# A change to a kernel

A Trainium2 kernel in raw Bass for eight cores. Each change is traced through the code before it is run; then its result is given, and at the end why.

## The inputs

The reference program's inputs, by name, type and shape, before any split over the cores:

~~~text
L0_attn_hidden_states: float32 [8, 2048, 2048]
L0_attn_Wq: float32 [2048, 2048]
L0_attn_Wk: float32 [2048, 2048]
L0_attn_Wv: float32 [2048, 2048]
L0_attn_Wo: float32 [2048, 2048]
L0_ffn_gate_w: float32 [32, 2048]
L0_ffn_Rg: float32 [128, 2048]
L0_ffn_Ru: float32 [128, 2048]
L0_ffn_Rd: float32 [128, 1408]
L0_ffn_Ug: float32 [32, 128, 128]
L0_ffn_Cg: float32 [32, 1408, 128]
L0_ffn_Uu: float32 [32, 128, 128]
L0_ffn_Cu: float32 [32, 1408, 128]
L0_ffn_Ud: float32 [32, 128, 128]
L0_ffn_Cd: float32 [32, 2048, 128]
L0_ffn_s_Rg: float32 [128, 2048]
L0_ffn_s_Ug: float32 [128, 128]
L0_ffn_s_Cg: float32 [2816, 128]
L0_ffn_s_Ru: float32 [128, 2048]
L0_ffn_s_Uu: float32 [128, 128]
L0_ffn_s_Cu: float32 [2816, 128]
L0_ffn_s_Rd: float32 [128, 2816]
L0_ffn_s_Ud: float32 [128, 128]
L0_ffn_s_Cd: float32 [2048, 128]
~~~

## The kernel

This version passes the check below. Parts that the changes do not touch are left out, as marked.

~~~python
import numpy as np
from contextlib import ExitStack
import concourse.bass as bass
import concourse.mybir as mybir
from concourse.bass_utils import run_bass_kernel_spmd
F32 = mybir.dt.float32
BF16 = mybir.dt.bfloat16
U32 = mybir.dt.uint32
AF = mybir.ActivationFunctionType
ALU = mybir.AluOpType
AX = mybir.AxisListType
B, S, H = 8, 2048, 2048
NH, HD = 32, 64
NHC = 16
E, I, R = 32, 1408, 128
NIC = 11
SI, NSC = 2816, 22
QT, NQT = 512, 4
EXPCAP = float(2 ** 30)
NT = 16
MT = 256
NM = 63
NLANE, PERLANE = 4, 16
XW = 260
XW2 = XW // 2
NOWHERE = 1 << 20
def _prep_inputs(ins):
    T = lambda a: np.ascontiguousarray(np.asarray(a).T.astype(np.float32, copy=False))
    d = {}
    d["WqT"] = T(ins["L0_attn_Wq"]); d["WkT"] = T(ins["L0_attn_Wk"])
    d["WvT"] = T(ins["L0_attn_Wv"]); d["WoT"] = T(ins["L0_attn_Wo"])
    d["rowT"] = np.ascontiguousarray(np.concatenate(
        [T(ins["L0_ffn_Rg"]), T(ins["L0_ffn_Ru"]), T(ins["L0_ffn_gate_w"])], axis=1))
    d["RdT"] = T(ins["L0_ffn_Rd"])
    tp = lambda a: np.transpose(np.asarray(a).astype(np.float32, copy=False), (0, 2, 1))
    d["U3T"] = np.ascontiguousarray(np.concatenate(
        [tp(ins["L0_ffn_Ug"]), tp(ins["L0_ffn_Uu"]), tp(ins["L0_ffn_Ud"])], axis=2)).reshape(E * R, 3 * R)
    d["CguT"] = np.ascontiguousarray(np.concatenate(
        [tp(ins["L0_ffn_Cg"]), tp(ins["L0_ffn_Cu"])], axis=2)).reshape(E * R, 2 * I)
    d["CdT"] = np.ascontiguousarray(tp(ins["L0_ffn_Cd"])).reshape(E * R, H)
    d["sRgT"] = T(ins["L0_ffn_s_Rg"]); d["sRuT"] = T(ins["L0_ffn_s_Ru"])
    d["sU3T"] = np.ascontiguousarray(np.concatenate(
        [T(ins["L0_ffn_s_Ug"]), T(ins["L0_ffn_s_Uu"]), T(ins["L0_ffn_s_Ud"])], axis=1))
    d["sCgT"] = T(ins["L0_ffn_s_Cg"]); d["sCuT"] = T(ins["L0_ffn_s_Cu"])
    d["sRdT"] = T(ins["L0_ffn_s_Rd"]); d["sCdT"] = T(ins["L0_ffn_s_Cd"])
    tri = np.tril(np.ones((128, 128), np.float32))
    d["c_trineg"] = -tri
    d["c_compneg"] = tri - 1.0
    d["c_before"] = np.triu(np.ones((128, 128), np.float32), 1)
    d["c_ones"] = np.ones((128, 128), np.float32)
    d["c_ident"] = np.eye(128, dtype=np.float32)
    key = 2 * np.arange(128)[:, None, None] + np.arange(2)[None, :, None]
    d["c_cap"] = np.where(key < np.arange(256)[None, None, :], EXPCAP, 0.0).astype(np.float32).reshape(128, 512)
    rows = lambda a: np.ascontiguousarray(np.broadcast_to(np.asarray(a, np.float32).reshape(1, -1), (128, np.size(a))))
    e = np.arange(E)
    d["c_iota"] = rows(e)
    d["c_tile"] = rows(np.arange(64))
    d["c_thr"] = rows(MT * np.arange(8))
    d["c_upto"] = rows((e[None, :] <= e[:, None]).astype(np.float32))
    p = np.arange(128)
    m = np.arange(NT)
    d["c_dst"] = np.ascontiguousarray((np.arange(4)[None, None, :] * S + m[None, :, None] * 128
                                       + p[:, None, None]).astype(np.float32).reshape(128, 64))
    col = np.zeros((128, 3), np.float32)
    col[:, 0] = p
    col[1:, 1] = E * R
    col[:, 2] = 4 * S + p
    d["c_col"] = col
    return d
DRAM_SHAPES = {
# ... lines 71 to 76 left out
    "c_ident": [128, 128], "c_cap": [128, 512], "c_iota": [128, E], "c_tile": [128, 64], "c_thr": [128, 8],
    "c_upto": [128, E * E], "c_dst": [128, 64], "c_col": [128, 3],
}
NCHUNK = 8
def attention_plan():
    groups = [(hp, qt, g, 256 if g == 2 * qt + 1 else 0)
              for hp in range(NHC) for qt in range(NQT) for g in range(2 * qt + 1, -1, -1)]
    per = len(groups) // NHC
    slots, done = {}, {}
    for hp in range(1, NHC):
        for n in range(4 * NCHUNK):
            c, part = divmod(n, 4)
            s = n * 55 // 32
            slots[(hp - 1) * per + s // 3, s % 3] = (hp, c, part)
            if part == 3:
                done[(hp - 1) * per + s // 3, s % 3] = hp * NCHUNK + c
    return groups, slots, done
GAP = 8
def feed_forward_plan():
# ... lines 96 to 99 left out
            t += GAP
        start[u] = t
        t += NSC if u[0] == "S" else 6
    end = t + 20
    at = {}
    def put(t, place, item):
        at.setdefault(t, {}).setdefault(place, []).append(item)
    for u in units:
# ... lines 108 to 130 left out
    first = start["M", 2]
    for n in range(64 * 16 // 4):
        put(first + n * 4 // 3, 4, ("V", n // 4, n % 4))
    order, ring = [("low", 0, 0, 0, p) for p in range(4)] + [("ranks",)], 0
    order += [("low", 1, 0, 1, p) for p in range(4)] + [("ring", 0, "zg", ("S", 0), 0), ("ring", 1, "zu", ("S", 0), 0)]
    ring = 2
    for t in range(end):
# ... lines 138 to 144 left out
def by_vector(kind, unit, i):
    if kind in ("x", "zd"):
        return True
    return kind == "y" and (i % 2 == 1 if unit[0] == "S" else i in (2, 6))
def build_program():
    nc = bass.Bass("TRN2", target_bir_lowering=False)
    dx = nc.dram_tensor("x", [S, H], F32, kind="ExternalInput").ap()
    dout = nc.dram_tensor("out", [S, H], F32, kind="ExternalOutput").ap()
    dr = {k: nc.dram_tensor(k, shp, F32, kind="ExternalInput").ap() for k, shp in DRAM_SHAPES.items()}
    d_xs = nc.dram_tensor("scr_slots", [64 * MT, XW2], U32, kind="Internal").ap()
    d_y = nc.dram_tensor("scr_y", [4 * S + 128, H], F32, kind="Internal").ap()
    d_v = nc.dram_tensor("scr_v", [S, H], BF16, kind="Internal").ap()
    zp0 = nc.alloc_psum_tensor("zp0", [128, 1024], F32)
    pL = nc.alloc_psum_tensor("pL", [128, 1024], F32)
    po = nc.alloc_psum_tensor("po", [128, 512], F32)
    pq = nc.alloc_psum_tensor("pq", [128, 512], F32)
    zp1 = nc.alloc_psum_tensor("zp1", [128, 1024], F32)
    bank = [zp0.ap()[:, 0:512], zp0.ap()[:, 512:1024], pL.ap()[:, 0:512], pL.ap()[:, 512:1024], po.ap(), pq.ap(),
            zp1.ap()[:, 0:512], zp1.ap()[:, 512:1024]]
# ... lines 164 to 167 left out
    G_BANK, U_BANK, V_BANK, D_BANK, RING = (0, 1), (2, 3), 4, 5, (6, 7)
    def sb(name, shape, dtype, scope=None):
        if scope is None:
            return nc.alloc_sbuf_tensor(name, shape, dtype)
        return scope.enter_context(nc.sbuf_tensor(name, shape, dtype))
    t_tri = sb("tri", [128, 128], BF16)
    t_comp = sb("comp", [128, 128], BF16)
    t_idb = sb("idb", [128, 128], BF16)
    t_cap = sb("cap", [128, 512], BF16)
    s_wo123 = ExitStack()
    t_wo = [None] + [sb(f"wo{i}", [128, NHC * QT], BF16, s_wo123) for i in range(1, 4)]
    s_wo123.close()
    s_x = ExitStack()
    t_xnF = sb("xnF", [128, NHC * S], BF16, s_x)
    s_ff = ExitStack()
    t_before = sb("before", [128, 128], BF16, s_ff)
# ... lines 184 to 187 left out
    t_dst = sb("dst", [128, 64], F32, s_ff)
# ... lines 189 to 193 left out
    t_w4 = sb("w4", [128, 64], F32, s_ff)
    t_pos = sb("pos", [128, 64], U32, s_ff)
    t_widx = sb("widx", [128, 64], U32, s_ff)
    t_rows = sb("rows", [128, NT * 2 * XW2], U32, s_ff)
    t_xt = [sb(f"xt{i}", [128, 2 * XW2], U32, s_ff) for i in range(6)]
    t_zin = sb("zin", [128, 512], BF16, s_ff)
    t_zz = [sb(f"zz{i}", [128, 1024], BF16, s_ff) for i in range(2)]
# ... lines 201 to 204 left out
    s_zr = ExitStack()
    t_zrow = [sb(f"zrow{i}", [128, 4 * XW2], U32, s_zr) for i in range(2)]
    s_zr.close()
    t_yst = [sb(f"yst{i}", [128, H], F32, s_ff) for i in range(2)]
    t_vst = [sb(f"vst{i}", [128, 512], BF16, s_ff) for i in range(3)]
    s_wv = ExitStack()
    t_wv = [sb(f"wv{i}", [128, NHC * 512], BF16, s_wv) for i in range(2)]
# ... lines 212 to 224 left out
    t_rw = sb("rw", [128, NHC * 288], BF16, s_p)
# ... lines 226 to 239 left out
    t_same = sb("same", [128, 64], F32, s_d)
# ... lines 241 to 244 left out
    t_sum = sb("sum", [128, 2 * NT], F32, s_d)
# ... lines 246 to 252 left out
    s_ff.close()
    s_at = ExitStack()
    t_oF = sb("oF", [128, NHC * S], BF16, s_at)
    t_wo[0] = sb("wo0", [128, NHC * QT], BF16, s_at)
    s_a2 = ExitStack()
    t_w = [sb(n, [128, NHC * 128], BF16, s_a2) for n in ("wq", "wk")]
    t_q = [sb(f"q{i}", [128, S], BF16, s_a2) for i in range(2)]
    t_k = [sb(f"k{i}", [128, S], BF16, s_a2) for i in range(2)]
    t_vtok = [sb(f"vtok{i}", [128, NHC * 128], BF16, s_a2) for i in range(2)]
    t_e = [[sb(f"e{i}{h}", [128, 2 * QT], BF16, s_a2) for h in "AB"] for i in range(3)]
    t_sp = [sb(f"sp{i}", [128, 2 * QT], BF16, s_a2) for i in range(3)]
    t_y = [sb(f"y{i}", [128, 2 * QT], BF16, s_a2) for i in range(2)]
    s_a2.close()
    t_ost = [sb(f"ost{i}", [128, H], F32, s_at) for i in range(3)]
    s_at.close()
    s_x.close()
    sem = nc.alloc_semaphore
    s_const = sem("const_loaded")
    s_rw = sem("row_weights_loaded")
    s_xl = [sem(f"x_loaded{i}") for i in range(3)]
    s_shw = sem("shared_weights_loaded")
    s_init = sem("slots_initialised")
    s_scat = [sem(f"rows_scattered{i}") for i in range(2)]
# ... lines 276 to 278 left out
    s_wcd = [sem(f"cd_loaded{i}") for i in range(NLANE)]
    s_wv = [sem(f"wv_loaded{i}") for i in range(2)]
    s_yst = [sem(f"y_stored{i}") for i in range(2)]
    s_ysc = [sem(f"y_scattered{i}") for i in range(2)]
    s_vst = [sem(f"v_stored{i}") for i in range(3)]
    s_w = [sem(f"w{n}_loaded") for n in "qk"]
    s_vt = [sem(f"vtok_loaded{i}") for i in range(2)]
# ... lines 286 to 288 left out
    s_zero = sem("zero_rows_ready")
# ... lines 290 to 320 left out
    s_dn = sem("down_filled")
    s_gud = sem("gu_used")
    s_rds = sem("rds_ready")
    s_vf = sem("v_filled")
    s_ve = sem("v_copied")
    s_pf = sem("chunk_filled")
    s_pe_ = sem("chunk_copied")
# ... lines 328 to 332 left out
    s_spu = sem("sp_used")
    s_tri = sem("suffix_ready")
# ... lines 335 to 338 left out
    s_of = sem("proj_filled")
    s_oev = sem("proj_copied_by_vector")
    s_oea = sem("proj_copied_by_scalar")
    NCONST = 12 * 16
    NSHARED = 8 * 16
    groups, slots, done = attention_plan()
    K = len(groups)
    PER = K // NHC
    start, order = feed_forward_plan()
    UNITS = [("S", tt) for tt in range(4)] + [("M", i) for i in range(NM)]
    NSTEP = {u: NSC if u[0] == "S" else 6 for u in UNITS}
    step0, n = {}, 0
    for u in UNITS:
        step0[u] = n
# ... lines 353 to 356 left out
    for item in order:
# ... lines 358 to 363 left out
    def evicted(n):
        who, before = ring[n]
        return (s_ringv, s_ringa)[who], before + 1
    def unit_before(u):
        i = UNITS.index(u)
        return UNITS[i - 1] if i else None
    def ordinal(u):
        return UNITS.index(u)
    def lane(i):
        return i % NLANE, i // NLANE
    def width(u, s):
        return 512 if u[0] == "S" or s < 5 else 256
    def ring_fill(pe, n):
        if n >= 2:
            pe.wait_ge(*evicted(n - 2))
    def feed_forward_done(eng):
        eng.wait_ge(s_ve, 64)
        eng.wait_ge(s_rds, len(UNITS))
        for n in (max(ring) - 1, max(ring)):
            eng.wait_ge(*evicted(n))
        for i in range(2):
            eng.wait_ge(s_yst[i], 16 * 8)
            eng.wait_ge(s_ysc[i], 16 * NM)
        for i in range(3):
            eng.wait_ge(s_vst[i], 16 * len(range(i, 64, 3)))
    def tensor_program(pe):
        pe.wait_ge(s_const, NCONST)
        for m in range(NT + 1):
            if m < NT:
                xn = t_xn[m % 2]
# ... lines 394 to 412 left out
                                   t_rw[:, hc * 288:(hc + 1) * 288],
                                   start=(hc == 0), stop=True, skip_group_check=(hc != 0))
                mm.then_inc(s_row, 1)
        pe.wait_ge(s_shw, NSHARED)
        for item in order:
            if item[0] == "low":
                _, n, tt, i, part = item
# ... lines 420 to 440 left out
            elif item[0] == "gate":
# ... lines 442 to 460 left out
                W = zg.shape[1]
# ... lines 462 to 474 left out
            elif item[0] == "down":
# ... lines 476 to 478 left out
                W = 512 if u[0] == "S" else 256
# ... lines 480 to 484 left out
                    first = s == 0 and c == 0
                    mm = pe.matmul(bank[D_BANK][:, 0:W], wd[:, (c0 + c) * 128:(c0 + c + 1) * 128],
                                   t_gu[n % 4][:, c * W:(c + 1) * W], start=first, stop=True, skip_group_check=not first)
                if s == NSTEP[u] - 1:
                    mm.then_inc(s_dn, 1)
                    pe.wait_ge(s_dn, o + 1)
                    pe.nop().then_inc(s_gud, 1)
                else:
                    mm.then_inc(s_gud, 1)
            elif item[0] == "ring":
                _, n, kind, u, i = item
                b = RING[n % 2]
# ... lines 497 to 516 left out
                elif kind == "zd":
                    pe.wait_ge(s_rds, o + 1)
                    ud = t_su3 if u[0] == "S" else t_u3[lane(u[1])[0]]
                    W = 512 if u[0] == "S" else 256
# ... lines 521 to 532 left out
            elif item[0] == "V":
# ... lines 534 to 544 left out
                                   start=(hc == 0), stop=True, skip_group_check=(hc != 0))
                if part == 3:
                    mm.then_inc(s_vf, 1)
        def piece(hp, c, part):
            n = hp * NCHUNK + c
            i, nt = divmod(c, 4)
            if part == 0:
                if n:
                    pe.wait_ge(s_pe_, n)
                if nt == 0:
                    pe.wait_ge(s_w[i], 16 * (hp + 1))
            for hc in range(4 * part, 4 * part + 4):
                mm = pe.matmul(bank[5], t_w[i][:, hc * 128:(hc + 1) * 128],
                               t_xnF[:, hc * S + nt * QT: hc * S + (nt + 1) * QT],
                               start=(hc == 0), stop=True, skip_group_check=(hc != 0))
            if part == 3:
                mm.then_inc(s_pf, 1)
        def z(k):
            hp, qt, g, c0 = groups[k]
            par = hp % 2
            if qt == 0 and g == 1:
                pe.wait_ge(s_pe_, NCHUNK * (hp + 1))
            if k:
                pe.wait_ge(s_eB, k)
            for ab in range(2):
                for hs in range(2):
                    p0 = 64 * hs
                    mm = pe.matmul(zpair[hs][:, 512 * ab + c0:512 * ab + QT],
                                   t_k[par][p0:p0 + 64, g * 256 + ab * 128:g * 256 + ab * 128 + 128],
                                   t_q[par][p0:p0 + 64, qt * QT + c0:(qt + 1) * QT], start=True, stop=True)
            mm.then_inc(s_z, 1)
        def suffix(k):
            hp, qt, g, c0 = groups[k]
            pe.wait_ge(s_n, k + 1)
            sp = t_sp[k % 3]
            for hs in range(2):
                mm = pe.matmul(bank_L[hs][:, c0:QT], t_tri[:], sp[:, 512 * hs + c0:512 * hs + QT],
                               start=c0 > 0, stop=True, skip_group_check=c0 == 0)
            mm.then_inc(s_tri, 1)
        def carry(k):
            hp, qt, g, c0 = groups[k]
            pe.wait_ge(s_y2, k + 1)
            sp = t_sp[k % 3]
            for hs in range(2):
                mm = pe.matmul(bank_L[hs][:, c0:QT], t_comp[:], sp[:, 512 * hs + c0:512 * hs + QT],
                               start=False, stop=True, skip_group_check=True)
            mm.then_inc(s_spu, 1)
        def out(k):
            hp, qt, g, c0 = groups[k]
            par, tile = hp % 2, hp * NQT + qt
            pe.wait_ge(s_att, k + 1)
            if qt == 0 and g == 1:
                pe.wait_ge(s_vt[par], 32 * (hp // 2 + 1))
            if g == 2 * qt + 1 and tile:
                pe.wait_ge(s_oc, tile)
            for hs in range(2):
                for ab in range(2):
                    v = t_vtok[par][:, g * 256 + ab * 128 + 64 * hs:g * 256 + ab * 128 + 64 * hs + 64]
                    fresh = c0 > 0 and ab == 0
                    mm = pe.matmul(bank[4][64 * hs:64 * hs + 64, c0:QT], v,
                                   t_e[k % 3][hs][:, 512 * ab + c0:512 * ab + QT],
                                   start=fresh, stop=True, skip_group_check=not fresh)
            mm.then_inc(s_o, 1)
        feed_forward_done(pe)
        for c in range(NCHUNK):
            for part in range(4):
                piece(0, c, part)
        z(0)
        for k in range(K + 1):
            if k + 1 < K:
# ... lines 615 to 622 left out
                out(k - 1)
            if k < K:
                suffix(k)
                if groups[k][2] == 0:
                    pe.wait_ge(s_tri, k + 1)
                    pe.nop().then_inc(s_spu, 1)
            if (k, 2) in slots:
                piece(*slots[k, 2])
        pe.wait_ge(s_oc, NHC * NQT)
# ... lines 632 to 643 left out
                               start=(hc == 0), stop=True, skip_group_check=(hc != 0))
            mm.then_inc(s_of, 1)
    def scalar_program(act):
        act.wait_ge(s_const, NCONST)
        for m in range(NT + 2):
            if m < NT:
                st = t_st[m % 2]
# ... lines 651 to 663 left out
            if m >= 2:
                r = m - 2
                act.wait_ge(s_rowv, r + 1)
                act.activation(t_rows[:].bitcast(BF16).rearrange("p (m k w) -> p m k w", m=NT, k=2)[:, r, :, 0:256],
                               bank[2 + r % 2][:, 0:256].unsqueeze(1).to_broadcast([128, 2, 256]),
                               AF.Copy).then_inc(s_rowa, 1)
        act.wait_ge(s_dl, 1)
        act.activation(t_ex[:], t_dl[:], AF.Exp).then_inc(s_ex, 1)
        for item in order:
            if item[0] == "low" and item[4] == 3:
                _, n, tt, i, part = item
                act.wait_ge(s_low, n + 1)
# ... lines 676 to 678 left out
            elif item[0] == "gate":
                _, t, u, s = item
                n = step0[u] + s
                W = width(u, s)
# ... lines 683 to 695 left out
                    act.activation(dst, bank[b], AF.Copy).then_inc(s_ringa, 1)
                else:
                    copy_y(act, u, i, b, s_ringa)
        def evict(n):
            hp, c = divmod(n, NCHUNK)
            act.wait_ge(s_pf, n + 1)
            if c < 4:
                act.activation(t_q[hp % 2][:, c * QT:(c + 1) * QT], bank[5], AF.Copy, scale=0.125).then_inc(s_pe_, 1)
            else:
                act.activation(t_k[hp % 2][:, (c - 4) * QT:(c - 3) * QT].rearrange("p (g t n) -> p g t n", g=2, t=2),
                               bank[5].rearrange("p (g n t) -> p g t n", g=2, t=2), AF.Copy).then_inc(s_pe_, 1)
        def e_of(k, hs):
            c0 = groups[k][3]
            act.wait_ge(s_z, k + 1)
            if k >= 3:
                act.wait_ge(s_o, k - 2)
            act.activation(t_e[k % 3][hs][:].rearrange("p (t q) -> p t q", t=2)[:, :, c0:],
                           zpair[hs].rearrange("p (t q) -> p t q", t=2)[:, :, c0:],
                           AF.Exp).then_inc((s_eA, s_eB)[hs], 1)
        def ln_of(k):
            c0 = groups[k][3]
            sp = t_sp[k % 3][:].rearrange("p (t q) -> p t q", t=2)[:, :, c0:]
            act.wait_ge(s_t, 2 * k + 2)
            act.activation(sp, sp, AF.Ln, bias=1.0).then_inc(s_n, 1)
        def y_of(k):
            c0 = groups[k][3]
            act.wait_ge(s_tri, k + 1)
            if k >= 2:
                act.wait_ge(s_att, k - 1)
            act.activation(t_y[k % 2][:].rearrange("p (t q) -> p t q", t=2)[:, :, c0:],
                           pair_L.rearrange("p (t q) -> p t q", t=2)[:, :, c0:], AF.Exp).then_inc(s_y2, 1)
        for c in range(NCHUNK):
            evict(c)
        e_of(0, 0)
        e_of(0, 1)
        for k in range(K):
# ... lines 732 to 743 left out
        for n in range(0, 64, 2):
# ... lines 745 to 748 left out
            act.activation(t_ost[tc % 3][:, ft * QT:(ft + 1) * QT], bank[n % 4], AF.Copy).then_inc(s_oea, 1)
    def y_rows(u, i):
        return 4 * u[1] + i // 4 if u[0] == "S" else 16 + 2 * u[1] + i // 4
    def y_stored(n):
        return (s_yst[n % 2], 16 * (n // 2 + 1)) if n < 16 else (s_ysc[n % 2], 16 * ((n - 16) // 2 + 1))
    def copy_y(eng, u, i, b, done_sem):
        n = y_rows(u, i)
        slot = n % 2
        if n >= 2:
            eng.wait_ge(*y_stored(n - 2))
        else:
            eng.wait_ge(s_init, 32 * 16)
        dst = t_yst[slot][:, (i % 4) * 512:(i % 4) * 512 + 512]
        if u[0] == "M":
            wt = t_xt[u[1] % 6][:].bitcast(F32)[:, (i // 4) * XW2 + 129:(i // 4) * XW2 + 130]
        if done_sem is s_ringa:
            if u[0] == "S":
                eng.activation(dst, bank[b], AF.Copy).then_inc(s_ringa, 1)
            else:
                eng.activation(dst, bank[b], AF.Copy, scale=wt).then_inc(s_ringa, 1)
        elif u[0] == "S":
            eng.tensor_copy(dst, bank[b]).then_inc(s_ringv, 1)
        else:
            eng.tensor_scalar(dst, bank[b], wt, None, op0=ALU.mult).then_inc(s_ringv, 1)
    def vector_program(v):
        n = 0
        v.wait_ge(s_const, NCONST)
        def stats(m, n):
            xb, st6, st = t_x[m % 3], t_st6[m % 2], t_st[m % 2]
            v.wait_ge(s_xl[m % 3], 16 * (m // 3 + 1))
            if m >= 2:
                v.wait_ge(s_norm, m - 1)
            for q in range(4):
                ins = v.bn_stats(st6[:, 6 * q:6 * q + 6], xb[:, q * 512:(q + 1) * 512])
            ins.then_inc(s_vec, 1); n += 1
            v.wait_ge(s_vec, n)
            v.bn_aggr(st[:, 0:2], st6[:]).then_inc(s_vec, 1); n += 1
            v.wait_ge(s_vec, n)
            v.tensor_scalar(st[:, 2:3], st[:, 1:2], 1e-5, None, op0=ALU.add).then_inc(s_var, 1)
            return n
# ... lines 789 to 809 left out
                            t_lg[:, r * E:(r + 1) * E]).then_inc(s_vec, 1); n += 1
        top3 = t_top[:].rearrange("p (m c) -> p m c", m=NT)
        mk = lambda a: a[:].rearrange("p (m k) -> p m k", m=NT)
        v.wait_ge(s_norm, NT)
        v.wait_ge(s_trB, NT)
        v.wait_ge(s_row, NT)
        v.wait_ge(s_vec, n)
# ... lines 817 to 872 left out
        v.wait_ge(s_vec, n)
        v.tensor_reduce(t_ej[:], big3(64, E), axis=AX.X, op=ALU.add).then_inc(s_vec, 1); n += 1
        v.wait_ge(s_vec, n)
        la = lambda a: a[:].rearrange("p (l r) -> p l r", l=NLANE)
        v.tensor_tensor(la(t_same)[:, :, 1:], la(t_ej)[:, :, 1:], la(t_ej)[:, :, 0:PERLANE - 1], op=ALU.is_equal)
        v.memset(la(t_same)[:, :, 0:1], 0.0)
        v.tensor_scalar(t_wi[:], t_ej[:], float(E - 1), float(R), op0=ALU.min, op1=ALU.mult).then_inc(s_vec, 1); n += 1
# ... lines 880 to 885 left out
        for item in order:
            if item[0] == "gate":
                _, t, u, s = item
                k = step0[u] + s
                W = width(u, s)
                v.wait_ge(s_g, k + 1)
                v.wait_ge(s_up, k + 1)
                if k >= 4:
                    v.wait_ge(s_gud, k - 3)
                v.tensor_tensor(t_gu[k % 4][:, 0:W], t_g[k % 4][:, 0:W], bank[U_BANK[k % 2]][:, 0:W],
                                op=ALU.mult).then_inc(s_gu, 1)
            elif item[0] == "down" and item[3] == NSTEP[item[2]] - 1:
                _, t, u, s = item
                o = ordinal(u)
                W = 512 if u[0] == "S" else 256
# ... lines 901 to 904 left out
            elif item[0] == "ring" and by_vector(*item[2:]):
# ... lines 906 to 913 left out
                elif kind == "zd":
                    W = 512 if u[0] == "S" else 256
# ... lines 916 to 927 left out
        def weigh(k, hs, n):
# ... lines 929 to 941 left out
            v.scalar_tensor_tensor(e[:, 1, c0:QT], e[:, 0, c0:QT], 1.0, e[:, 1, c0:QT],
                                   op0=ALU.add, op1=ALU.mult).then_inc(s_vec, 1); n += 1
            if k >= 3 and hs == 0:
                v.wait_ge(s_spu, k - 2)
            v.wait_ge(s_vec, n)
            v.tensor_tensor(t_sp[k % 3][:, 512 * hs + c0:512 * hs + QT], e[:, 0, c0:QT], e[:, 1, c0:QT],
                            op=ALU.add).then_inc(s_t, 1)
            return n
        def att(k):
            c0 = groups[k][3]
            v.wait_ge(s_y2, k + 1)
            for hs in range(2):
                e = t_e[k % 3][hs][:].rearrange("p (t q) -> p t q", t=2)[:, :, c0:]
                y = t_y[k % 2][:, 512 * hs + c0:512 * hs + QT].unsqueeze(1).to_broadcast([128, 2, QT - c0])
                ins = v.tensor_tensor(e, e, y, op=ALU.mult)
            ins.then_inc(s_att, 1)
        def close(k):
            hp, qt, g, c0 = groups[k]
            v.wait_ge(s_o, k + 1)
            v.tensor_copy(t_oF[:, hp * S + qt * QT: hp * S + (qt + 1) * QT], bank[4]).then_inc(s_oc, 1)
# ... lines 962 to 977 left out
            v.tensor_copy(t_ost[tc % 3][:, ft * QT:(ft + 1) * QT], bank[m % 4]).then_inc(s_oev, 1)
    def gpsimd_program(g):
        last_weight_row, last_slot, last_y_row = g.to_reg(E * R - 1), g.to_reg(64 * MT - 1), g.to_reg(4 * S + 127)
        for dst, src in ((t_tri, "c_trineg"), (t_comp, "c_compneg"), (t_idb, "c_ident"), (t_cap, "c_cap"),
                         (t_before, "c_before"), (t_ones, "c_ones"), (t_iota, "c_iota"), (t_tile, "c_tile"),
                         (t_thr, "c_thr"), (t_upto, "c_upto"), (t_dst, "c_dst"), (t_col, "c_col")):
            g.dma_start(dst[:], dr[src]).then_inc(s_const, 16)
        g.dma_start(t_rw[:].rearrange("p (c f) -> p c f", c=NHC),
                    dr["rowT"].rearrange("(c p) f -> p c f", c=NHC)).then_inc(s_rw, 16)
        for i in range(2):
            g.memset(t_zrow[i][:], 0).then_inc(s_zero, 1)
        g.wait_ge(s_zero, 2)
        for i in range(2):
            g.memset(t_zrow[i][:].rearrange("p (r w) -> p r w", r=4)[:, :, 128:129], NOWHERE).then_inc(s_zero, 1)
        g.wait_ge(s_zero, 4)
        g.wait_ge(s_const, NCONST)
        g.tensor_copy(t_zrow[0][:, 128:129], t_col[:, 2:3]).then_inc(s_zero, 1)
        for i, name in enumerate(("sRgT", "sRuT")):
            g.dma_start(t_srgu[i][:].rearrange("p (c f) -> p c f", c=NHC),
# ... lines 997 to 1005 left out
        def gather(dst, table, i, done_sem):
            la, r = lane(i)
            j = la * PERLANE + r
            g.indirect_dma_start(out=dst[la][:], out_offset=None, in_=dr[table],
                                 in_offset=bass.IndirectOffsetOnAxis(ap=t_widx[:, j:j + 1], axis=0),
                                 bounds_check=last_weight_row, oob_is_err=False).then_inc(done_sem[la], 16)
        def scatter(k, m):
            g.indirect_dma_start(out=d_xs, out_offset=bass.IndirectOffsetOnAxis(ap=t_pos[:, 4 * m + k:4 * m + k + 1], axis=0),
                                 in_=t_rows[:, (2 * m + k % 2) * XW2:(2 * m + k % 2 + 1) * XW2], in_offset=None,
                                 bounds_check=last_slot, oob_is_err=False).then_inc(s_scat[k % 2], 16)
# ... lines 1016 to 1039 left out
        for item in order:
# ... lines 1041 to 1051 left out
            if item[0] == "ring" and item[3][0] == "M" and item[2] == "y" and item[4] % 4 == 3:
                _, n, kind, u, i = item
                half = i // 4
                slot = y_rows(u, i) % 2
                for q in range(4 * half, 4 * half + 4):
                    g.wait_ge(*evicted(ring_at["y", u, q]))
                idx = t_xt[u[1] % 6][:, half * XW2 + 128:half * XW2 + 129]
# ... lines 1059 to 1063 left out
            if item[0] == "V" and item[2] == 3 and item[1] in (15, 31):
                g.wait_ge(s_vf, item[1] + 1)
                load_wv(g, item[1] // 16 + 2)
        feed_forward_done(g)
        passes = [dx] + [d_y[k * S:(k + 1) * S, :] for k in range(4)]
        nacc = 0
        for hp in range(NHC):
            for i, name in enumerate(("WqT", "WkT")):
                if hp:
                    g.wait_ge(s_pf, (hp - 1) * NCHUNK + 4 * i + 4)
                g.dma_start(t_w[i][:].rearrange("p (c f) -> p c f", c=NHC),
                            dr[name][:, hp * 128:(hp + 1) * 128].rearrange("(c p) f -> p c f", c=NHC)
                            ).then_inc(s_w[i], 16)
            for _ in range(5):
                a, r = divmod(nacc, NT)
                if r == 0 and a:
# ... lines 1080 to 1093 left out
            g.dma_start(dout[tc * 128:(tc + 1) * 128, :], t_ost[tc % 3][:], accum_op=ALU.add).then_inc(s_ost[tc % 3], 16)
        for i in range(3):
            g.wait_ge(s_ost[i], 16 * len(range(i, NT, 3)))
    def load_wv(g, ft):
        g.dma_start(t_wv[ft % 2][:].rearrange("p (c f) -> p c f", c=NHC),
                    dr["WvT"][:, ft * 512:(ft + 1) * 512].rearrange("(c p) f -> p c f", c=NHC)).then_inc(s_wv[ft % 2], 16)
    def load_wo(g, ft):
        g.dma_start(t_wo[ft][:].rearrange("p (c f) -> p c f", c=NHC),
                    dr["WoT"][:, ft * 512:(ft + 1) * 512].rearrange("(c p) f -> p c f", c=NHC)).then_inc(s_wo[ft], 16)
    def sync_program(sp):
        for m in range(NT):
            if m >= 3:
                sp.wait_ge(s_norm, m - 2)
            sp.dma_start(t_x[m % 3][:], dx[m * 128:(m + 1) * 128, :]).then_inc(s_xl[m % 3], 16)
        sp.wait_ge(s_zero, 5)
        for i in range(32):
            sp.dma_start(d_xs.rearrange("(p r) w -> p r w", p=128)[:, 4 * i:4 * i + 4, :],
                         t_zrow[0 if i == 0 else 1][:].rearrange("p (r w) -> p r w", r=4)).then_inc(s_init, 16)
        def load_slots(i):
            la, r = lane(i)
            j = la * PERLANE + r
            if i >= 6:
                for q in (3, 7):
                    sp.wait_ge(*y_stored(y_rows(("M", i - 6), q)))
            sp.dma_start(t_xt[i % 6][:].rearrange("p (h w) -> p h w", h=2),
                         d_xs[j * MT:(j + 1) * MT, :].rearrange("(h p) w -> p h w", h=2)).then_inc(s_xt[i % 6], 16)
        for item in order:
            if item[0] == "ring" and item[3][0] == "S" and item[2] == "y" and item[4] % 4 == 3:
                _, n, kind, u, i = item
                slot = y_rows(u, i) % 2
                for q in range(i - 3, i + 1):
                    sp.wait_ge(*evicted(ring_at["y", u, q]))
                r0 = u[1] * QT + (i // 4) * 128
                sp.dma_start(dout[r0:r0 + 128, :], t_yst[slot][:]).then_inc(s_yst[slot], 16)
# ... lines 1128 to 1142 left out
        for hp in range(NHC):
# ... lines 1144 to 1151 left out
        def _(e):
            tensor_program(e)
        @block.scalar
        def _(e):
            scalar_program(e)
        @block.vector
        def _(e):
            vector_program(e)
        @block.gpsimd
        def _(e):
            gpsimd_program(e)
        @block.sync
        def _(e):
            sync_program(e)
    return nc
def kernel(**inputs):
    x = np.asarray(inputs["L0_attn_hidden_states"], dtype=np.float32)
    host = _prep_inputs(inputs)
    nc = build_program()
    in_maps = []
    for c in range(8):
        m = {"x": np.ascontiguousarray(x[c])}
        m.update(host)
        in_maps.append(m)
    res_ = run_bass_kernel_spmd(nc, in_maps, core_ids=list(range(8)))
    return np.stack([res_.results[c]["out"] for c in range(8)], axis=0)
~~~

## The check

Each version is built for the chip and then run in the instruction-level simulator with its race detector on. The run must end, and the outputs must be finite and agree with the reference within bounds. A version can fail by a data race, a semaphore race, a deadlock, NaN or inf, wrong values, a read of memory that it has not written, or a refusal by the build. The simulator fills memory that was never written with NaN and refuses most reads of bytes that still belong to an earlier tile.

## Change 1, to the kernel above

~~~diff
--- before.py
+++ after.py
@@ -20,9 +20,10 @@
 NT = 16
 MT = 256
 NM = 63
-NLANE, PERLANE = 4, 16
-XW = 260
+NLANE, PERLANE = 3, 21
+XW = 288
 XW2 = XW // 2
+FF_BYTES = 69056
 NOWHERE = 1 << 20
 def _prep_inputs(ins):
     T = lambda a: np.ascontiguousarray(np.asarray(a).T.astype(np.float32, copy=False))
@@ -100,7 +101,7 @@
             t += GAP
         start[u] = t
         t += NSC if u[0] == "S" else 6
-    end = t + 20
+    end = t + 32
     at = {}
     def put(t, place, item):
         at.setdefault(t, {}).setdefault(place, []).append(item)
@@ -131,6 +132,8 @@
     first = start["M", 2]
     for n in range(64 * 16 // 4):
         put(first + n * 4 // 3, 4, ("V", n // 4, n % 4))
+    for n in range(32):
+        put(first + 256 * 4 // 3 + 1 + n, 4, ("first", n // 4, n % 4))
     order, ring = [("low", 0, 0, 0, p) for p in range(4)] + [("ranks",)], 0
     order += [("low", 1, 0, 1, p) for p in range(4)] + [("ring", 0, "zg", ("S", 0), 0), ("ring", 1, "zu", ("S", 0), 0)]
     ring = 2
@@ -194,6 +197,9 @@
     t_w4 = sb("w4", [128, 64], F32, s_ff)
     t_pos = sb("pos", [128, 64], U32, s_ff)
     t_widx = sb("widx", [128, 64], U32, s_ff)
+    s_r = ExitStack()
+    t_yst = [None, None] + [sb(f"yst{i}", [128, H], F32, s_r) for i in (2, 3)]
+    s_r.close()
     t_rows = sb("rows", [128, NT * 2 * XW2], U32, s_ff)
     t_xt = [sb(f"xt{i}", [128, 2 * XW2], U32, s_ff) for i in range(6)]
     t_zin = sb("zin", [128, 512], BF16, s_ff)
@@ -205,7 +211,7 @@
     s_zr = ExitStack()
     t_zrow = [sb(f"zrow{i}", [128, 4 * XW2], U32, s_zr) for i in range(2)]
     s_zr.close()
-    t_yst = [sb(f"yst{i}", [128, H], F32, s_ff) for i in range(2)]
+    t_yst[0:2] = [sb(f"yst{i}", [128, H], F32, s_ff) for i in range(2)]
     t_vst = [sb(f"vst{i}", [128, 512], BF16, s_ff) for i in range(3)]
     s_wv = ExitStack()
     t_wv = [sb(f"wv{i}", [128, NHC * 512], BF16, s_wv) for i in range(2)]
@@ -253,21 +259,25 @@
     s_ff.close()
     s_at = ExitStack()
     t_oF = sb("oF", [128, NHC * S], BF16, s_at)
-    t_wo[0] = sb("wo0", [128, NHC * QT], BF16, s_at)
     s_a2 = ExitStack()
+    sb("pad", [128, FF_BYTES // 2 - NHC * S], BF16, s_a2)
     t_w = [sb(n, [128, NHC * 128], BF16, s_a2) for n in ("wq", "wk")]
-    t_q = [sb(f"q{i}", [128, S], BF16, s_a2) for i in range(2)]
-    t_k = [sb(f"k{i}", [128, S], BF16, s_a2) for i in range(2)]
+    t_q = [sb("q0", [128, S], BF16, s_a2)]
+    t_k = [sb("k0", [128, S], BF16, s_a2)]
+    t_q += [sb("q1", [128, S], BF16, s_a2)]
+    t_k += [sb("k1", [128, S], BF16, s_a2)]
     t_vtok = [sb(f"vtok{i}", [128, NHC * 128], BF16, s_a2) for i in range(2)]
     t_e = [[sb(f"e{i}{h}", [128, 2 * QT], BF16, s_a2) for h in "AB"] for i in range(3)]
     t_sp = [sb(f"sp{i}", [128, 2 * QT], BF16, s_a2) for i in range(3)]
     t_y = [sb(f"y{i}", [128, 2 * QT], BF16, s_a2) for i in range(2)]
+    t_wo[0] = sb("wo0", [128, NHC * QT], BF16, s_a2)
     s_a2.close()
     t_ost = [sb(f"ost{i}", [128, H], F32, s_at) for i in range(3)]
     s_at.close()
     s_x.close()
     sem = nc.alloc_semaphore
     s_const = sem("const_loaded")
+    s_ident = sem("identity_loaded")
     s_rw = sem("row_weights_loaded")
     s_xl = [sem(f"x_loaded{i}") for i in range(3)]
     s_shw = sem("shared_weights_loaded")
@@ -279,7 +289,7 @@
     s_wcd = [sem(f"cd_loaded{i}") for i in range(NLANE)]
     s_wv = [sem(f"wv_loaded{i}") for i in range(2)]
     s_yst = [sem(f"y_stored{i}") for i in range(2)]
-    s_ysc = [sem(f"y_scattered{i}") for i in range(2)]
+    s_ysc = [sem(f"y_scattered{i}") for i in range(4)]
     s_vst = [sem(f"v_stored{i}") for i in range(3)]
     s_w = [sem(f"w{n}_loaded") for n in "qk"]
     s_vt = [sem(f"vtok_loaded{i}") for i in range(2)]
@@ -339,7 +349,7 @@
     s_of = sem("proj_filled")
     s_oev = sem("proj_copied_by_vector")
     s_oea = sem("proj_copied_by_scalar")
-    NCONST = 12 * 16
+    NCONST = 11 * 16
     NSHARED = 8 * 16
     groups, slots, done = attention_plan()
     K = len(groups)
@@ -364,9 +374,11 @@
     def evicted(n):
         who, before = ring[n]
         return (s_ringv, s_ringa)[who], before + 1
-    def unit_before(u):
-        i = UNITS.index(u)
-        return UNITS[i - 1] if i else None
+    def gu_read(n):
+        o = max(i for i, u in enumerate(UNITS) if step0[u] <= n)
+        if n == step0[UNITS[o]] + NSTEP[UNITS[o]] - 1:
+            return s_dn, o + 1
+        return s_gud, n + 1 - o
     def ordinal(u):
         return UNITS.index(u)
     def lane(i):
@@ -376,6 +388,10 @@
     def ring_fill(pe, n):
         if n >= 2:
             pe.wait_ge(*evicted(n - 2))
+    def sp_read(k):
+        if groups[k][2] == 0:
+            return s_tri, k + 1
+        return s_spu, k + 1 - sum(g[2] == 0 for g in groups[:k])
     def feed_forward_done(eng):
         eng.wait_ge(s_ve, 64)
         eng.wait_ge(s_rds, len(UNITS))
@@ -383,11 +399,12 @@
             eng.wait_ge(*evicted(n))
         for i in range(2):
             eng.wait_ge(s_yst[i], 16 * 8)
-            eng.wait_ge(s_ysc[i], 16 * NM)
+        for n in range(16 + 2 * NM - 4, 16 + 2 * NM):
+            eng.wait_ge(*y_stored(n))
         for i in range(3):
             eng.wait_ge(s_vst[i], 16 * len(range(i, 64, 3)))
     def tensor_program(pe):
-        pe.wait_ge(s_const, NCONST)
+        pe.wait_ge(s_ident, 16)
         for m in range(NT + 1):
             if m < NT:
                 xn = t_xn[m % 2]
@@ -413,6 +430,23 @@
                                    t_rw[:, hc * 288:(hc + 1) * 288],
                                    start=(hc == 0), stop=True, skip_group_check=(hc != 0))
                 mm.then_inc(s_row, 1)
+        def piece(hp, c, part):
+            n = hp * NCHUNK + c
+            i, nt = divmod(c, 4)
+            if part == 0:
+                if n:
+                    pe.wait_ge(s_pe_, n)
+                else:
+                    pe.wait_ge(s_ve, 64)
+                if nt == 0:
+                    pe.wait_ge(s_w[i], 16 * (hp + 1))
+            for hc in range(4 * part, 4 * part + 4):
+                mm = pe.matmul(bank[V_BANK] if hp == 0 else bank[5], t_w[i][:, hc * 128:(hc + 1) * 128],
+                               t_xnF[:, hc * S + nt * QT: hc * S + (nt + 1) * QT],
+                               start=(hc == 0), stop=True, skip_group_check=(hc != 0))
+            if part == 3:
+                mm.then_inc(s_pf, 1)
+        pe.wait_ge(s_const, NCONST)
         pe.wait_ge(s_shw, NSHARED)
         for item in order:
             if item[0] == "low":
@@ -485,12 +519,7 @@
                     first = s == 0 and c == 0
                     mm = pe.matmul(bank[D_BANK][:, 0:W], wd[:, (c0 + c) * 128:(c0 + c + 1) * 128],
                                    t_gu[n % 4][:, c * W:(c + 1) * W], start=first, stop=True, skip_group_check=not first)
-                if s == NSTEP[u] - 1:
-                    mm.then_inc(s_dn, 1)
-                    pe.wait_ge(s_dn, o + 1)
-                    pe.nop().then_inc(s_gud, 1)
-                else:
-                    mm.then_inc(s_gud, 1)
+                mm.then_inc(s_dn if s == NSTEP[u] - 1 else s_gud, 1)
             elif item[0] == "ring":
                 _, n, kind, u, i = item
                 b = RING[n % 2]
@@ -545,20 +574,8 @@
                                    start=(hc == 0), stop=True, skip_group_check=(hc != 0))
                 if part == 3:
                     mm.then_inc(s_vf, 1)
-        def piece(hp, c, part):
-            n = hp * NCHUNK + c
-            i, nt = divmod(c, 4)
-            if part == 0:
-                if n:
-                    pe.wait_ge(s_pe_, n)
-                if nt == 0:
-                    pe.wait_ge(s_w[i], 16 * (hp + 1))
-            for hc in range(4 * part, 4 * part + 4):
-                mm = pe.matmul(bank[5], t_w[i][:, hc * 128:(hc + 1) * 128],
-                               t_xnF[:, hc * S + nt * QT: hc * S + (nt + 1) * QT],
-                               start=(hc == 0), stop=True, skip_group_check=(hc != 0))
-            if part == 3:
-                mm.then_inc(s_pf, 1)
+            elif item[0] == "first":
+                piece(0, item[1], item[2])
         def z(k):
             hp, qt, g, c0 = groups[k]
             par = hp % 2
@@ -606,9 +623,6 @@
                                    start=fresh, stop=True, skip_group_check=not fresh)
             mm.then_inc(s_o, 1)
         feed_forward_done(pe)
-        for c in range(NCHUNK):
-            for part in range(4):
-                piece(0, c, part)
         z(0)
         for k in range(K + 1):
             if k + 1 < K:
@@ -623,9 +637,6 @@
                 out(k - 1)
             if k < K:
                 suffix(k)
-                if groups[k][2] == 0:
-                    pe.wait_ge(s_tri, k + 1)
-                    pe.nop().then_inc(s_spu, 1)
             if (k, 2) in slots:
                 piece(*slots[k, 2])
         pe.wait_ge(s_oc, NHC * NQT)
@@ -644,7 +655,6 @@
                                start=(hc == 0), stop=True, skip_group_check=(hc != 0))
             mm.then_inc(s_of, 1)
     def scalar_program(act):
-        act.wait_ge(s_const, NCONST)
         for m in range(NT + 2):
             if m < NT:
                 st = t_st[m % 2]
@@ -669,6 +679,14 @@
                                AF.Copy).then_inc(s_rowa, 1)
         act.wait_ge(s_dl, 1)
         act.activation(t_ex[:], t_dl[:], AF.Exp).then_inc(s_ex, 1)
+        def evict(n):
+            hp, c = divmod(n, NCHUNK)
+            act.wait_ge(s_pf, n + 1)
+            if c < 4:
+                act.activation(t_q[hp % 2][:, c * QT:(c + 1) * QT], bank[V_BANK if hp == 0 else 5], AF.Copy, scale=0.125).then_inc(s_pe_, 1)
+            else:
+                act.activation(t_k[hp % 2][:, (c - 4) * QT:(c - 3) * QT].rearrange("p (g t n) -> p g t n", g=2, t=2),
+                               bank[V_BANK if hp == 0 else 5].rearrange("p (g n t) -> p g t n", g=2, t=2), AF.Copy).then_inc(s_pe_, 1)
         for item in order:
             if item[0] == "low" and item[4] == 3:
                 _, n, tt, i, part = item
@@ -696,14 +714,8 @@
                     act.activation(dst, bank[b], AF.Copy).then_inc(s_ringa, 1)
                 else:
                     copy_y(act, u, i, b, s_ringa)
-        def evict(n):
-            hp, c = divmod(n, NCHUNK)
-            act.wait_ge(s_pf, n + 1)
-            if c < 4:
-                act.activation(t_q[hp % 2][:, c * QT:(c + 1) * QT], bank[5], AF.Copy, scale=0.125).then_inc(s_pe_, 1)
-            else:
-                act.activation(t_k[hp % 2][:, (c - 4) * QT:(c - 3) * QT].rearrange("p (g t n) -> p g t n", g=2, t=2),
-                               bank[5].rearrange("p (g n t) -> p g t n", g=2, t=2), AF.Copy).then_inc(s_pe_, 1)
+            elif item[0] == "first" and item[2] == 3:
+                evict(item[1])
         def e_of(k, hs):
             c0 = groups[k][3]
             act.wait_ge(s_z, k + 1)
@@ -724,8 +736,6 @@
                 act.wait_ge(s_att, k - 1)
             act.activation(t_y[k % 2][:].rearrange("p (t q) -> p t q", t=2)[:, :, c0:],
                            pair_L.rearrange("p (t q) -> p t q", t=2)[:, :, c0:], AF.Exp).then_inc(s_y2, 1)
-        for c in range(NCHUNK):
-            evict(c)
         e_of(0, 0)
         e_of(0, 1)
         for k in range(K):
@@ -749,15 +759,23 @@
             act.activation(t_ost[tc % 3][:, ft * QT:(ft + 1) * QT], bank[n % 4], AF.Copy).then_inc(s_oea, 1)
     def y_rows(u, i):
         return 4 * u[1] + i // 4 if u[0] == "S" else 16 + 2 * u[1] + i // 4
+    def y_buffer(n):
+        return n % 2 if n < 16 else n % 4
     def y_stored(n):
-        return (s_yst[n % 2], 16 * (n // 2 + 1)) if n < 16 else (s_ysc[n % 2], 16 * ((n - 16) // 2 + 1))
+        return (s_yst[n % 2], 16 * (n // 2 + 1)) if n < 16 else (s_ysc[n % 4], 16 * ((n - 16) // 4 + 1))
+    def y_before(n):
+        before = [k for k in range(n) if y_buffer(k) == y_buffer(n)]
+        return before[-1] if before else None
     def copy_y(eng, u, i, b, done_sem):
         n = y_rows(u, i)
-        slot = n % 2
-        if n >= 2:
-            eng.wait_ge(*y_stored(n - 2))
+        slot = y_buffer(n)
+        if y_before(n) is not None:
+            eng.wait_ge(*y_stored(y_before(n)))
+        elif n < 2:
+            eng.wait_ge(s_init, 32 * 16)
         else:
-            eng.wait_ge(s_init, 32 * 16)
+            for k in range(2):
+                eng.wait_ge(s_scat[k], 16 * 2 * NT)
         dst = t_yst[slot][:, (i % 4) * 512:(i % 4) * 512 + 512]
         if u[0] == "M":
             wt = t_xt[u[1] % 6][:].bitcast(F32)[:, (i // 4) * XW2 + 129:(i // 4) * XW2 + 130]
@@ -772,7 +790,6 @@
             eng.tensor_scalar(dst, bank[b], wt, None, op0=ALU.mult).then_inc(s_ringv, 1)
     def vector_program(v):
         n = 0
-        v.wait_ge(s_const, NCONST)
         def stats(m, n):
             xb, st6, st = t_x[m % 3], t_st6[m % 2], t_st[m % 2]
             v.wait_ge(s_xl[m % 3], 16 * (m // 3 + 1))
@@ -810,6 +827,7 @@
                             t_lg[:, r * E:(r + 1) * E]).then_inc(s_vec, 1); n += 1
         top3 = t_top[:].rearrange("p (m c) -> p m c", m=NT)
         mk = lambda a: a[:].rearrange("p (m k) -> p m k", m=NT)
+        v.wait_ge(s_const, NCONST)
         v.wait_ge(s_norm, NT)
         v.wait_ge(s_trB, NT)
         v.wait_ge(s_row, NT)
@@ -873,7 +891,8 @@
         v.wait_ge(s_vec, n)
         v.tensor_reduce(t_ej[:], big3(64, E), axis=AX.X, op=ALU.add).then_inc(s_vec, 1); n += 1
         v.wait_ge(s_vec, n)
-        la = lambda a: a[:].rearrange("p (l r) -> p l r", l=NLANE)
+        la = lambda a: a[:, 0:NM].rearrange("p (l r) -> p l r", l=NLANE)
+        v.memset(t_same[:, NM:64], 0.0)
         v.tensor_tensor(la(t_same)[:, :, 1:], la(t_ej)[:, :, 1:], la(t_ej)[:, :, 0:PERLANE - 1], op=ALU.is_equal)
         v.memset(la(t_same)[:, :, 0:1], 0.0)
         v.tensor_scalar(t_wi[:], t_ej[:], float(E - 1), float(R), op0=ALU.min, op1=ALU.mult).then_inc(s_vec, 1); n += 1
@@ -891,7 +910,7 @@
                 v.wait_ge(s_g, k + 1)
                 v.wait_ge(s_up, k + 1)
                 if k >= 4:
-                    v.wait_ge(s_gud, k - 3)
+                    v.wait_ge(*gu_read(k - 4))
                 v.tensor_tensor(t_gu[k % 4][:, 0:W], t_g[k % 4][:, 0:W], bank[U_BANK[k % 2]][:, 0:W],
                                 op=ALU.mult).then_inc(s_gu, 1)
             elif item[0] == "down" and item[3] == NSTEP[item[2]] - 1:
@@ -942,7 +961,7 @@
             v.scalar_tensor_tensor(e[:, 1, c0:QT], e[:, 0, c0:QT], 1.0, e[:, 1, c0:QT],
                                    op0=ALU.add, op1=ALU.mult).then_inc(s_vec, 1); n += 1
             if k >= 3 and hs == 0:
-                v.wait_ge(s_spu, k - 2)
+                v.wait_ge(*sp_read(k - 3))
             v.wait_ge(s_vec, n)
             v.tensor_tensor(t_sp[k % 3][:, 512 * hs + c0:512 * hs + QT], e[:, 0, c0:QT], e[:, 1, c0:QT],
                             op=ALU.add).then_inc(s_t, 1)
@@ -978,12 +997,13 @@
             v.tensor_copy(t_ost[tc % 3][:, ft * QT:(ft + 1) * QT], bank[m % 4]).then_inc(s_oev, 1)
     def gpsimd_program(g):
         last_weight_row, last_slot, last_y_row = g.to_reg(E * R - 1), g.to_reg(64 * MT - 1), g.to_reg(4 * S + 127)
-        for dst, src in ((t_tri, "c_trineg"), (t_comp, "c_compneg"), (t_idb, "c_ident"), (t_cap, "c_cap"),
+        g.dma_start(t_idb[:], dr["c_ident"]).then_inc(s_ident, 16)
+        g.dma_start(t_rw[:].rearrange("p (c f) -> p c f", c=NHC),
+                    dr["rowT"].rearrange("(c p) f -> p c f", c=NHC)).then_inc(s_rw, 16)
+        for dst, src in ((t_tri, "c_trineg"), (t_comp, "c_compneg"), (t_cap, "c_cap"),
                          (t_before, "c_before"), (t_ones, "c_ones"), (t_iota, "c_iota"), (t_tile, "c_tile"),
                          (t_thr, "c_thr"), (t_upto, "c_upto"), (t_dst, "c_dst"), (t_col, "c_col")):
             g.dma_start(dst[:], dr[src]).then_inc(s_const, 16)
-        g.dma_start(t_rw[:].rearrange("p (c f) -> p c f", c=NHC),
-                    dr["rowT"].rearrange("(c p) f -> p c f", c=NHC)).then_inc(s_rw, 16)
         for i in range(2):
             g.memset(t_zrow[i][:], 0).then_inc(s_zero, 1)
         g.wait_ge(s_zero, 2)
@@ -1052,7 +1072,7 @@
             if item[0] == "ring" and item[3][0] == "M" and item[2] == "y" and item[4] % 4 == 3:
                 _, n, kind, u, i = item
                 half = i // 4
-                slot = y_rows(u, i) % 2
+                slot = y_buffer(y_rows(u, i))
                 for q in range(4 * half, 4 * half + 4):
                     g.wait_ge(*evicted(ring_at["y", u, q]))
                 idx = t_xt[u[1] % 6][:, half * XW2 + 128:half * XW2 + 129]
@@ -1064,16 +1084,17 @@
             if item[0] == "V" and item[2] == 3 and item[1] in (15, 31):
                 g.wait_ge(s_vf, item[1] + 1)
                 load_wv(g, item[1] // 16 + 2)
+            if item[0] == "V" and item[2] == 3 and item[1] == 47:
+                g.wait_ge(s_vf, 48)
+                for i in range(2):
+                    load_qk(g, 0, i)
         feed_forward_done(g)
         passes = [dx] + [d_y[k * S:(k + 1) * S, :] for k in range(4)]
         nacc = 0
         for hp in range(NHC):
-            for i, name in enumerate(("WqT", "WkT")):
-                if hp:
-                    g.wait_ge(s_pf, (hp - 1) * NCHUNK + 4 * i + 4)
-                g.dma_start(t_w[i][:].rearrange("p (c f) -> p c f", c=NHC),
-                            dr[name][:, hp * 128:(hp + 1) * 128].rearrange("(c p) f -> p c f", c=NHC)
-                            ).then_inc(s_w[i], 16)
+            for i in range(2 if hp else 0):
+                g.wait_ge(s_pf, (hp - 1) * NCHUNK + 4 * i + 4)
+                load_qk(g, hp, i)
             for _ in range(5):
                 a, r = divmod(nacc, NT)
                 if r == 0 and a:
@@ -1094,6 +1115,10 @@
             g.dma_start(dout[tc * 128:(tc + 1) * 128, :], t_ost[tc % 3][:], accum_op=ALU.add).then_inc(s_ost[tc % 3], 16)
         for i in range(3):
             g.wait_ge(s_ost[i], 16 * len(range(i, NT, 3)))
+    def load_qk(g, hp, i):
+        g.dma_start(t_w[i][:].rearrange("p (c f) -> p c f", c=NHC),
+                    dr[("WqT", "WkT")[i]][:, hp * 128:(hp + 1) * 128].rearrange("(c p) f -> p c f", c=NHC)
+                    ).then_inc(s_w[i], 16)
     def load_wv(g, ft):
         g.dma_start(t_wv[ft % 2][:].rearrange("p (c f) -> p c f", c=NHC),
                     dr["WvT"][:, ft * 512:(ft + 1) * 512].rearrange("(c p) f -> p c f", c=NHC)).then_inc(s_wv[ft % 2], 16)
@@ -1120,7 +1145,7 @@
         for item in order:
             if item[0] == "ring" and item[3][0] == "S" and item[2] == "y" and item[4] % 4 == 3:
                 _, n, kind, u, i = item
-                slot = y_rows(u, i) % 2
+                slot = y_buffer(y_rows(u, i))
                 for q in range(i - 3, i + 1):
                     sp.wait_ge(*evicted(ring_at["y", u, q]))
                 r0 = u[1] * QT + (i // 4) * 128
~~~

### Trace

1. The hunks, in order.
 - Constants: `NLANE, PERLANE` 4,16→3,21. `XW` 260→288, so `XW2` 130→144. `FF_BYTES` is new.
 - Plan: `end = t + 32`, and 32 `("first", c, part)` items.
 - SBUF: `yst2`, `yst3` alias `t_rows`. A `pad` comes before `wq`, `wk`, `q0`, `k0`, `q1`, `k1`. `wo0` moves to the end of `s_a2`.
 - Semaphores: `s_ident` is new, `s_ysc` has four, and `NCONST` is 11*16.
 - `gu_read` and `sp_read` replace the nop increments of `s_gud` and `s_spu`; `unit_before` is removed.
 - Head 0's projections (`piece(0,..)`, `evict`) run in the `order` loop on `V_BANK`.
 - `y_buffer`, `y_before`, `y_stored` handle four y buffers. `t_same` covers 63 columns. Constant loads are reordered. `load_qk` is new.

2. Constants. The list on `s_const` is tri, comp, cap, before, ones, iota, tile, thr, upto, dst, col: 11, so 176 is met exactly. `t_idb` signals `s_ident`, and PE waits 16 before its transposes. PE waits `s_const` before `order`, Vector before the routing statistics, GpSimd before reading `t_col`. ScalarE has no wait left; its printed instructions read no loaded constant directly. Lines 651-663 and 789-809 are left out.

3. Lanes. `lane(i)` gives `(i%3, i//3)` and j = la*21+r: i=0→0, i=31→31 (lane 1, r 10), i=62→62. All are inside 64 columns and 64*256 slot rows. `a[:, 0:NM]` has 63 = 3*21 columns. `[:, :, 1:]` against `[:, :, 0:20]` is 20 against 20. The three first columns and column 63 get zero, so all of `t_same` is written before the `s_vec` increment. The gathers' reuse waits and their placement are left out.

4. Does the wider row read unwritten bytes? Words 0..127 come from the ScalarE copy of 256 bf16; 128 and 129 are the destination and weight. Their writers are partly left out. No printed line writes words 130..143 of `t_rows`, yet `scatter` moves all 144 words. The DMA is a U32 to U32 copy, so NaN fill is only bits to it. `t_xt` then carries these words, and the printed readers take 128 (index) and 129 (weight); the transpose reads are left out. The values cannot reach the result through any printed line. Whether a plain integer copy of unwritten words is itself refused is unknown; this stays open as a risk. `t_zrow` is memset whole, and the 4-row views agree at 576 words.

5. The y buffers. Rows 14 and 15 are shared rows in buffers 0 and 1. n=16: `y_before` 14, wait `s_yst[0]` 16*8. n=18: no earlier row in buffer 2, so wait both `s_scat` at 512. Each has 2*16 scatters of 16 = 512, so every read of `t_rows` has ended. `yst2`+`yst3` take 16384 bytes, under `t_rows`' 16*2*144*4 = 18432. n=20 waits `s_ysc[0]` 16. n=141: buffer 1, after n=137, 16*31. The final waits cover n=138..141: 16*31, 16*31, 16*32, 16*32, matching 31 rows for residues 2,3 and 32 for 0,1. The scatter's increment is left out. One DMA is in flight per semaphore. The buffers close.

6. `gu_read`. Unit 0 has steps 0..21. Step 20 gives `s_gud` 21; step 21 gives `s_dn` 1; step 22 gives `s_gud` 22, the 22nd non-final increment. The counts agree. PE's own wait on `s_dn` goes with the nop; the Trainium skill's tensor engine page says MATMULs complete in program order, and no PE instruction read that result. Left-out waits on `s_gud` cannot be tested.

7. `sp_read`. Head 0 starts g=1,0,3,2,1,0. k=0: `s_spu` 1. k=1 (g=0): `s_tri` 2. k=2: 3-1=2, the second carry. The removed PE wait on `s_tri` could have ordered the L banks: `suffix(2)` follows `out(1)`, which waits `s_att` 2. `att(1)` waited `s_y2` 2, so ScalarE's read of L has ended. It closes.

8. Head 0's early projections. V's last part is at first+340; `first` runs first+342..373. Units M2..M62 span 61*6 = 366, so `end` is first+398 and no item is lost. PE's first piece waits `s_ve` 64, so `V_BANK` (4) is drained, while `down` uses bank 5. Each next chunk waits `s_pe_`, and ScalarE's evict waits `s_pf` at the matching item: no cycle in the common order. `z(0)` waits `s_pe_` 8, so bank 4 is free before `out(0)`. Head 1's bank 5 pieces follow `feed_forward_done`, which waits all of `s_rds`.

9. Where do the early bytes land? `oF` 65536 + pad 3520 = 69056. Then wq, wk, q0, k0 of 4096 each end at 85440, exactly 16384 bytes, the size of `wv0`. q1, k1 and vtok fill the next 16384, the size of `wv1`. The printed part of `s_ff` before `t_wv` adds to 51200 and the rest is left out, so the constant's exact start cannot be formed; the sizes fit only the reading that `t_wv` starts there. `load_qk` waits `s_vf` 48, and slices 32..47 are `wv0`'s last. q0 and k0 are written after later matmuls. On that reading there is no conflict with `wv1`, read by V 48..63.

10. `load_qk(g, 1, 0)` waits `s_pf` 4, and `i=1` waits 8; `s_w` reaches 32 for head 1. The loads are ordered after their readers.

11. Space of the attention stage: 65536 (xnF) + 1792 (constants) + 69056 + 8192 (w) + 16384 (q, k) + 8192 (vtok) + 12288 (e) + 6144 (sp) + 4096 (y) + 16384 (wo0) = 208064 bytes. The Trainium skill's SBUF page leaves about 208 KiB, so about 4,800 remain. `t_ost` spans offsets 65536..90112 and `wo0` 124352..140736: disjoint. `ost` overlays w, q, k, and is written only after `s_of`, behind PE's wait on all `s_oc`.

12. Weighing: no printed line yields a certain fault. The riskiest new access is the write of wq..k0 while the feed-forward still runs; `g.wait_ge(s_vf, 48)` and the 16384-byte fit close it, given `FF_BYTES`. The remaining doubts are the unwritten row padding (G), an inexact `FF_BYTES` (B), and left-out waits on `s_gud` (D). The forecast is a pass.

Verdict before the run: it passes the check (chance of passing: 66 in 100).

### Result

The version read memory that it had not written, or went out of bounds.

~~~text
RuntimeError: Attempt to read data for sbuf tensor rows (id: 30) accessed memory that's partially uninitialized
~~~

## Trying a fix

Step 4 already found this fault: `rows` is `t_rows`, whose words 130..143 no printed line writes although `scatter` reads all 144 since `XW = 288`. A repair can write that padding before the first scatter; narrowing the row instead would shift the layout behind `FF_BYTES`.

~~~diff
--- before.py
+++ after.py
@@ -279,4 +279,5 @@
     s_const = sem("const_loaded")
     s_ident = sem("identity_loaded")
+    s_pad = sem("row_padding_ready")
     s_rw = sem("row_weights_loaded")
     s_xl = [sem(f"x_loaded{i}") for i in range(3)]
@@ -998,4 +999,6 @@
     def gpsimd_program(g):
         last_weight_row, last_slot, last_y_row = g.to_reg(E * R - 1), g.to_reg(64 * MT - 1), g.to_reg(4 * S + 127)
+        g.memset(t_rows[:].rearrange("p (r w) -> p r w", r=2 * NT)[:, :, 130:XW2], 0).then_inc(s_pad, 1)
+        g.wait_ge(s_pad, 1)
         g.dma_start(t_idb[:], dr["c_ident"]).then_inc(s_ident, 16)
         g.dma_start(t_rw[:].rearrange("p (c f) -> p c f", c=NHC),
~~~

The memset writes 14 words in each of 32 rows, 448 per partition, and GpSimd waits for it before any load or scatter, so the padding is defined. PE waits on `s_ident`, which places its work behind the memset too. `s_zero` keeps its counts and no SBUF is added; one semaphore is. The inexact `FF_BYTES` and left-out waits on `s_gud` remain as hidden risks, so a pass is likely but not certain. Chance of passing: 78 in 100.

The patched version passed the check.

The run confirms that defined padding lets `scatter` pass; the patched version was not run on a chip. The patch cures the fault, but `g.wait_ge(s_pad, 1)` stands earlier than it need: only the scatters read `t_rows`, in the printed code, so the wait could stand just before them. The overlap of the memset with GpSimd's first loads is given up. If the left-out reads of `t_xt` also leave words 130..143 alone, the memset defines bits that no result depends on, and only the check needs it. That the forecast's other risks, `FF_BYTES` and the waits on `s_gud`, did no harm holds for this check alone.

## Why change 1 failed

The check fails a read of memory that the version has not written. The message names the tensor `rows` and no instruction, but the only printed reads of `t_rows` are the DMAs in `scatter`, and writing words 130..143 was enough to pass. So a plain U32 copy counts as a read: this DMA was refused because part of what it covers was unwritten. Before the change `XW2` was 130 and the same `scatter` passed, so the writers, partly left out, filled the row and there was no padding.

On a chip the padding would hold leftover bits copied to `d_xs` and back into `t_xt`. The printed compute reads there take only words 128 and 129, but the reads feeding the matmuls are left out, so harm is not settled; not run.

The trace in hindsight. Step 4 reached the place, weighed it the wrong way and left it open as a mere risk. Its argument that a "U32 to U32 copy" makes NaN fill "only bits" asks whether the values can harm the result. The check as stated also fails "a read of memory that it has not written", whoever uses the value afterwards. Calling the refusal "unknown" left that stated rule unused, and step 12 ranked the fault among doubts. Comparing the new `XW2` with the old one, under which the same `scatter` passed, would have shown that words 130..143 are new padding, and that stated rule would have settled the refusal.

Step 9 says `load_qk` is safe because "slices 32..47 are `wv0`'s last"; by `load_wv(g, item[1] // 16 + 2)` and `ft % 2`, this agrees. Step 5's end counts, 31 and 32 rows, also recount correctly.

To carry over. When a row or stride constant grows, compare the words the writers fill with the words each DMA sends; padding that is copied but never written fails this check even if nobody uses its value.
